# A change to a kernel

A Trainium2 kernel in raw Bass. Each change is traced through the code before it is run; then its result is given, and at the end why.

## The inputs

From the reference program:

~~~python
kernel_name = 'mk_adj_resnorm_d4_adj_64_10cda7'
~~~

The reference program's inputs, by name, type and shape:

~~~text
x: float32 [4096, 64]
adj: float32 [4096, 4096]
L0_gnn_weight: float32 [4, 64, 64]
L1_gnn_W_gat: float32 [64, 64]
L1_gnn_a_gat: float32 [128, 1]
L1_gnn_w_ih_e: float32 [192, 128]
L1_gnn_w_hh_e: float32 [192, 64]
L1_gnn_b_ih_e: float32 [192]
L1_gnn_b_hh_e: float32 [192]
L1_gnn_w_ih_n: float32 [192, 64]
L1_gnn_w_hh_n: float32 [192, 64]
L1_gnn_b_ih_n: float32 [192]
L1_gnn_b_hh_n: float32 [192]
L2_gnn_weight: float32 [64, 64]
L2_gnn_bias: float32 [64]
L3_gnn_weight: float32 [64, 64]
L3_gnn_bias: float32 [64]
~~~

## The kernel

This version passes the check below. Parts that the changes do not touch are left out, as marked.

~~~python
from contextlib import ExitStack
import numpy as np
import concourse.bass as bass
from concourse import mybir
ALU = mybir.AluOpType
ACT = mybir.ActivationFunctionType
AX_X = mybir.AxisListType.X
F32 = mybir.dt.float32
BF16 = mybir.dt.bfloat16
I16 = mybir.dt.int16
U8 = mybir.dt.uint8
P = 128
N = 4096
F = 64
NB = N // P
QC = 1024
NQ = N // QC
GB = 4
NS = NB // GB
HALF = 512
CB = QC // P
RING = 4
SLOTS = NQ * NS
# ... lines 24 to 38 left out
def adjacency_stack(nc, adjT, x, xT, cheb_w, gatWT, gat_a2, wieT, wheT, bie, bhe, winT, whnT, bin_, bhn,
                    w2, b2, w3, b3, out):
    adj_slots = adjT.rearrange("(g k p) (q c) -> p g k q c", k=GB, p=P, c=QC)
    codes_dram = nc.dram_tensor("codes", [SLOTS, 2, P, GB * HALF], U8, kind="Internal").ap()
    ctx = ExitStack()
    with ctx:
        def sb(name, shape, dt=F32):
            return ctx.enter_context(nc.sbuf_tensor(name, shape, dt))
        def sem(name):
            return ctx.enter_context(nc.semaphore(name))
        ps = ctx.enter_context(nc.psum_tensor("ps", [P, 8, HALF], F32))
# ... lines 50 to 52 left out
        Y = sb("Y", [P, NB, F])
# ... lines 54 to 59 left out
        stats = sb("stats", [P, 10, NB])
# ... lines 61 to 81 left out
        w3_sb = sb("w3_sb", [F, F])
# ... lines 83 to 87 left out
        def carve(words, reset=None):
# ... lines 89 to 92 left out
            assert at[0] <= WORK, at[0]
# ... lines 94 to 101 left out
        linked_in = sets[0][:, GB * HALF:2 * GB * HALF].bitcast(BF16).rearrange("p (q h c) -> p q h c", q=NQ, h=2)
        mask, later = (w[:, 0:GB * HALF].bitcast(BF16).rearrange("p (t k c) -> p t k c", t=2, k=GB) for w in sets)
        xT_parts = [w[0:F, GB * HALF:2 * GB * HALF] for w in sets]
        codes = carve(2 * GB * HALF // 4).bitcast(U8).rearrange("p (t k c) -> p t k c", t=2, k=GB)
# ... lines 106 to 108 left out
        assert at[0] <= WORK - 2 * GB * QC
# ... lines 110 to 119 left out
        h2T = carve(HALF)
# ... lines 121 to 132 left out
        U_COLS = 128
        KD = F + 5
        ROWS = 96
        fold_hi = carve(4 * HALF, 0).rearrange("p (i c) -> p i c", c=HALF)
        aggT = carve(N // 2)
        angles = carve(3 * QC).rearrange("p (u c) -> p u c", u=3)
        fold_odd = carve(8 * HALF).rearrange("p (i c) -> p i c", c=HALF)
        assert at[0] == 11 * QC
        U = carve(NB * U_COLS).rearrange("p (b f) -> p b f", f=U_COLS)
        U_E, U_POS, U_NEG, U_B, U_A = range(F, F + 5)
        dist_region = carve(N)
        UT = dist_region[0:ROWS, :]
        signs_w = dist_region[MOVE:MOVE + 3, 0:N // 2].bitcast(BF16)
        signs_m = dist_region[MOVE:MOVE + 3, N // 2:N].bitcast(BF16)
# ... lines 147 to 153 stand in the diff
        sums2_in = [turn_in[:]] * 3 + [x_moved_words[:, 0:QC]]
        points = ring[:, 1, 2:4, :].rearrange("p k c -> p (k c)").rearrange("p (b f) -> p b f", f=F)
        rooms = [fold_odd[:, 4 * i:4 * i + 4, :].rearrange("p i c -> p (i c)").rearrange("p (b f) -> p b f", f=F)
                 for i in range(2)]
        def strip(quad):
            return ring[:, 2 + quad % 2].rearrange("p k (t c) -> p (k t) c", c=HALF)
        def strip_part(quad, t):
            return ring[:, 2 + quad % 2].rearrange("p k (i t c) -> p t (k i) c", i=2, t=2)[:, t]
        def own_blocks(slot, s):
            first = slot[:, 0, s * GB * P:(s * GB + 1) * P]
            return bass.AP(first.tensor, first.offset, [first.ap[0], (QC + P, GB), (1, P)])
        UNITS = NQ * (NQ + 1) // 2 * CB
        TURN_OF = (0, 1, 4, 5, 2, 3, 6, 7)
        class Unit:
            def __init__(self, n, J, I, k):
                self.n, self.J, self.I, self.k = n, J, I, k if J == I else TURN_OF[k]
                k = self.k
                self.off = J != I
                self.rows = J * CB + k
# ... lines 173 to 175 left out
        off_left = [(J, I, k) for I in range(NQ) for J in range(I) for k in range(CB)]
        own_left = [(I, I, k) for I in range(NQ) for k in range(CB)]
        units, off_units, own_units = [], [], []
        for five in range(UNITS // 5):
            for kind in "OODOD" if five < UNITS // 5 - 1 else "OOODD":
                left, stream = (off_left, off_units) if kind == "O" else (own_left, own_units)
                u = Unit(len(units), *left.pop(0))
                u.place = len(stream)
                stream.append(u)
                units.append(u)
        for stream in (off_units, own_units):
            for u, before, after in zip(stream, [None] + stream, stream[1:] + [None]):
                u.first = not before or before.I != u.I
                u.last = not after or after.I != u.I
        ends = [u for u in units if u.last]
        for stream in (off_units, own_units):
            done = 0
            for u in stream:
                u.kept_before = done
                if u.last:
                    done = ends.index(u) + 1
        for u in units:
            u.sums = 4 if u.off else 5
            u.edges = ring[:, 0, u.place % 4, :] if u.off else ring[:, 1, u.place % 2, :]
        for u in off_units:
            u.offs = u.place
            u.quad = u.place // GB
            u.cols = slice(u.place % GB * P, (u.place % GB + 1) * P)
# ... lines 204 to 222 stand in the diff
            products_end.append(n - 1)
        def unit_at(n):
            return units[n] if 0 <= n < UNITS else None
        def off_at(n):
            u = unit_at(n)
            return u if u and u.off else None
        PAIRS = 2 * NS
        L2_TILES = [(Q, s) for part in ((0, 1, 2, 3), (4, 5), (6, 7)) for Q in (0, 1) for s in part]
        L2_TILES += [(Q, s) for Q in (2, 3) for s in range(NS)]
        def ends_at(Q):
            return L2_TILES.index((Q, NS - 1))
# ... lines 234 to 236 left out
        GROUPS = ((0, 1), (2,), (3,))
        ROOT_AT, SCALE_AT = (21, 29), (22, 30)
        ACT_ONLY = 12
        def wait_for_room(eng, i):
            if i == 1:
                eng.wait_ge(pair_used, 2 + 2 * (SLOTS - RING + 2))
            if i in (2, 3):
                eng.wait_ge(pair_used, 2 + 2 * SLOTS)
            if i >= DECAYS:
                eng.wait_ge(decay_used, i - DECAYS + 1)
# ... lines 247 to 284 left out
        part_made = [[sem(f"part{m}_made{l}") for m in range(3)] for l in (1, 2)]
# ... lines 286 to 315 left out
        decay_used = sem("decay_used")
# ... lines 317 to 336 left out
        root_made = sem("root_made")
        inv_made = sem("inv_made")
        sum_made = sem("sum_made")
        angle_made = sem("angle_made")
        g_made = sem("g_made")
        weighted = sem("weighted")
        gathered = sem("gathered")
# ... lines 344 to 350 stand in the diff
        mirror_added = sem("mirror_added")
        moved_made = sem("moved_made")
        moved_kept = sem("moved_kept")
        points_made = sem("points_made")
        scale_steps = sem("scale_steps")
        scales_made = sem("scales_made")
# ... lines 357 to 372 left out
        SCALE2_STEPS = 18
        NORM_SUMS = 5
        class Tile:
            def __init__(self, t):
                self.t = t
                self.p, rest = divmod(t, SLOTS)
# ... lines 379 to 387 left out
                self.ranked = self.t if self.p == 0 else self.t - SLOTS if self.p == 2 else None
                self.half = self.p // 2
                self.rows = ((0,), (1, 2), (3,))[self.p]
        tiles = [Tile(t) for t in range(3 * SLOTS)]
        turns0 = 3 * NQ
        held, last_use, in_slot = [None] * RING0, [-1] * RING0, [0] * RING0
        kept = set()
        for a in tiles:
            want = (a.q, a.g)
            if a.t % SLOTS == 0:
# ... lines 398 to 405 left out
            else:
                a.slot = held.index(want)
# ... lines 408 to 410 left out
            a.room = ring[:, a.slot] if a.slot < RING else spare[:, a.slot - RING]
# ... lines 412 to 419 left out
        def _(sp):
            def wait_for_last_use(t):
                sp.wait_ge(tile_multiplied, t + 1)
                sp.wait_ge(tile_masked, t + 1)
                if t >= SLOTS:
                    sp.wait_ge(tile_signed, min(t + 1 - SLOTS, SLOTS))
            for a in tiles:
# ... lines 427 to 430 left out
                sp.dma_start(a.room, adj_slots[:, a.g:a.g + 1, :, a.q:a.q + 1, :].rearrange(
# ... lines 432 to 444 left out
            for u in range(2):
                sp.wait_ge(codes_stored[u], SLOTS * 16)
# ... lines 447 to 451 left out
            sp.wait_ge(pair_used, 2 + 2 * (SLOTS - RING + 1))
# ... lines 453 to 458 left out
            def load_off(u):
                r = u.place // 2 % 2
                b = u.J * CB + u.k
                src = adj_slots[:, b // GB:b // GB + 1, b % GB:b % GB + 2, u.I:u.I + 1, :].rearrange(
                    "p a k b c -> p (a k) (b c)")
                sp.dma_start(ring[:, 0, 2 * r:2 * r + 2], src).then_inc(edges_in[0][r], 16)
            def load_own(u):
                src = adj_slots[:, u.rows // GB:u.rows // GB + 1, u.rows % GB, u.I:u.I + 1, :].rearrange(
                    "p a b c -> p (a b c)")
                sp.dma_start(u.edges, src).then_inc(edges_in[1][u.place % 2], 16)
            def load_strip(quad):
                J, I = units[quad_ends[quad]].J, units[quad_ends[quad]].I
                for t in range(2):
                    first = t * HALF + quad % 2 * 2 * P
                    src = adj_slots[:, I * 2:(I + 1) * 2, :, J:J + 1, first:first + 2 * P].rearrange(
                        "p g k b c -> p (g k) (b c)")
                    sp.dma_start(strip_part(quad, t), src).then_inc(strip_in[quad % 2], 16)
            for r in (2, 3):
                sp.wait_ge(pair_used, 2 + 2 * (SLOTS - RING + r + 1))
                load_strip(r - 2)
            wait_for_codes_read(SLOTS - 2)
            load_off(off_units[0])
            sp.wait_ge(decay_used, SLOTS - 2)
            for u in own_units[0:2]:
                load_own(u)
            wait_for_codes_read(SLOTS)
            load_off(off_units[2])
            turns = [(own_units[i - 2].n + 1, 0, i) for i in range(2, len(own_units))]
            turns += [(off_units[i - 3].n + 1, 1, i) for i in range(4, len(off_units), 2)]
            turns += [(quad_ends[q - 2] + 1, 2, q) for q in range(2, len(quad_ends))]
            for done, kind, i in sorted(turns):
                if kind == 0:
                    sp.wait_ge(gathered, done)
                    load_own(own_units[i])
                if kind == 1:
                    sp.wait_ge(gathered, done)
# ... lines 495 to 499 left out
        def _(pool):
            steps = [0]
            def step(ins):
                steps[0] += 1
                ins.then_inc(pool_steps, 1)
                pool.wait_ge(pool_steps, steps[0])
            def diagonal(ap, base, fill, width):
                step(nc.gpsimd.affine_select(out=ap, in_=ap, compare_op=ALU.not_equal, fill=fill, base=base,
                                             pattern=[[-1, width]], channel_multiplier=1))
# ... lines 509 to 534 left out
            for i in range(SLOTS):
# ... lines 536 to 539 left out
            def copy_last_signs(h):
                cols = slice(3 * QC + h * HALF, 3 * QC + (h + 1) * HALF)
                pool.wait_ge(ut_copied, 4 + h)
                nc.gpsimd.tensor_scalar(signs_w[:, cols], UT[F:F + 3, cols], -FAR / DIST_SCALE, None,
# ... lines 544 to 548 left out
            for u in units:
                pool.wait_ge(g_made, u.n + 1)
                if u.off:
# ... lines 552 to 555 left out
                if u.n in (LAST_AT + 3, LAST_AT + 5):
                    pool.wait_ge(weighted, u.n + 1)
                    copy_last_signs((u.n - LAST_AT - 3) // 2)
        @block.tensor
        def _(pe):
            def first(n):
# ... lines 562 to 566 left out
                for c in range(8):
                    b = n * 8 + c
                    part = xT_parts[n // 2][:, b % (NB // 2) * P:(b % (NB // 2) + 1) * P]
                    mm = nc.tensor.matmul(ps[:, 4 + n % 2, c * F:(c + 1) * F], part, w_first[:], start=True, stop=True)
                mm.then_inc(first_ready, 1)
            def att_weights():
                pe.wait_ge(first_read, 4)
                nc.tensor.matmul(ps[:, 4, 0:2], gatWT_sb[:], gat_a_sb[:], start=True, stop=True)
                nc.tensor.matmul(ps[:, 4, F:2 * F], w3_pick[:], w3_sb[:], start=True, stop=True)
                nc.tensor.matmul(ps[:, 5, 0:3 * F], gatWT_sb[:], winT_sb[:], start=True, stop=True).then_inc(
                    gat_ready, 1)
            def rank(a):
                u = a.ranked % 2
                for j in range(GB):
                    k = GB - 1 - j
                    bank = (2, 3, 6, 7)[k]
# ... lines 583 to 585 left out
                    nc.tensor.matmul(ps[:, bank, :], later_or_self[:], mask[:, u, k, :], start=True, stop=False)
                    mm = nc.tensor.matmul(ps[:, bank, :], minus_ones[:], later[:, u, j, :], start=False, stop=True)
                    if j % 2:
                        mm.then_inc(rank_ready, 1)
            def count(a):
                u = a.t % 2
                pe.wait_ge(tile_signed, a.t - SLOTS + 1)
                if a.s == 0:
                    if a.turn == NQ:
                        pe.wait_ge(codes_made, 2 * SLOTS)
                    else:
                        pe.wait_ge(counts_copied, a.turn - NQ)
                for h in range(2):
                    for k in range(GB):
                        mm = nc.tensor.matmul(ps[k * 32:(k + 1) * 32, 6 + h, :], ones[:],
                                              signs[:, u, k, h * HALF:(h + 1) * HALF], start=a.s == 0,
                                              stop=a.s == NS - 1)
                mm.then_inc(counts_made, 1)
            def turn(n):
                last = tiles[n * NS]
                pe.wait_ge(product_copied, 2 * (n + 1))
                for c in range(CB):
                    mm = nc.tensor.matmul(ps[:, last.banks + c // 4, (c % 4) * P:(c % 4 + 1) * P],
                                          turn_in[:, c * P:(c + 1) * P], turn_w[:, last.p, :], start=True, stop=True)
                mm.then_inc(turned, 1)
                if last.p == 1:
# ... lines 612 to 622 left out
            for a in tiles:
# ... lines 624 to 633 left out
                for pair in range(2):
                    for h in range(2):
                        start, stop = a.s == 0 and pair == 0, a.s == NS - 1 and pair == 1
                        cols = slice(h * HALF, (h + 1) * HALF)
                        for i in range(2):
                            k = 2 * pair + i
                            mm = nc.tensor.matmul(ps[i * F:(i + 1) * F, a.banks + h, :], rows_of(a, k),
                                                  a.room[:, k, cols], start=start, stop=stop)
# ... lines 642 to 644 left out
                if a.t == 2 * SLOTS:
                    pe.wait_ge(counts_copied, NQ)
                    pe.wait_ge(counts_read, NQ)
                if a.p == 1:
                    count(a)
                else:
                    rank(a)
                if 3 <= a.t < 7:
                    first(a.t - 3)
# ... lines 654 to 656 left out
            pe.wait_ge(row_added, 4 * SLOTS)
            pe.wait_ge(codes_made, 4 * SLOTS)
# ... lines 659 to 694 left out
            def hidden(n, blocks):
                pe.wait_ge(sums_weighted, n + 1)
                pe.wait_ge(scores_read, n + 1)
                for c in blocks:
                    bank, cols = 5 + c % 3, slice(c * P, (c + 1) * P)
                    if c >= 3:
                        pe.wait_ge(hid_read, n * CB + c - 2)
                    nc.tensor.matmul(ps[:, bank, :], hT[:, cols], w_hid[:].rearrange("p g n -> p (g n)"),
                                     start=True, stop=True)
                    nc.tensor.matmul(ps[:, bank, 0:3 * F], turn_in[:, cols], w_edge[:], start=False, stop=True,
                                     skip_group_check=True)
                    nc.tensor.matmul(ps[:, bank, 4 * F:7 * F], weighted_in[:, cols], w_att[:], start=False, stop=True,
                                     skip_group_check=True).then_inc(hid_ready, 1)
            def turn_rows(n):
# ... lines 709 to 711 left out
                for j in range(CB // 2):
                    two = Y[:, n * CB + 2 * j:n * CB + 2 * j + 2, :].rearrange("p c f -> p (c f)")
# ... lines 714 to 721 left out
            for q in range(NQ):
                for m in range(PAIRS):
# ... lines 724 to 742 left out
                    for i in range(2):
# ... lines 744 to 747 left out
                        for h in range(2):
                            cols = slice(h * HALF, (h + 1) * HALF)
# ... lines 750 to 755 left out
                            for t in range(3):
                                part = parts[:, g * GB + k, t * F:(t + 1) * F]
                                nc.tensor.matmul(ps[0:F, 2 + h, :], part, more[:, pair, i, cols],
                                                 start=start and t == 0, stop=stop and t == 2)
                                mm = nc.tensor.matmul(ps[F:P, 2 + h, :], part, less[:, pair, i, cols],
                                                      start=start and t == 0, stop=stop and t == 2)
                    mm.then_inc(pair_used, 1)
            def decayed(i):
# ... lines 764 to 775 left out
                for k in range(GB):
                    for h in range(2):
                        w = decay[i % DECAYS][:, k, h * HALF:(h + 1) * HALF].bitcast(BF16)
                        nc.tensor.matmul(ps[:, 2 * Q + h, :], parts2[:, s * GB + k, 0:2 * F], w,
                                         start=s == 0 and k == 0, stop=False)
                for k in (0, 2):
                    for h in range(2):
                        for t in range(2):
                            w = decay[i % DECAYS][:, k + t, h * HALF:(h + 1) * HALF].bitcast(BF16)
# ... lines 785 to 787 left out
                mm.then_inc(decay_used, 1)
# ... lines 789 to 795 left out
            def turn_nodes(n):
                pe.wait_ge(ext_ready, n + 1)
                for c in range(CB):
                    mm = nc.tensor.transpose(ps[:, 2 * n + c // 4, (c % 4) * P:(c % 4 + 1) * P], U[:, n * CB + c, :],
                                             ident[:])
                mm.then_inc(uv_ready, 1)
            def wait_for_copies(n):
                pe.wait_ge(ut_copied, n)
                pe.wait_ge(vt_copied, n)
                pe.wait_ge(vt_tail_copied, n)
# ... lines 806 to 812 stand in the diff
                    mm = nc.tensor.transpose(ps[:, 7, c * P:(c + 1) * P], U[:, 3 * CB + h * GB + c, :], ident[:])
                mm.then_inc(uv_ready, 1)
            turn_h(3)
            score(3)
            for i in range(3):
                decayed(i)
            spread_shares(3)
# ... lines 820 to 830 left out
            def distances(u):
                if u.first:
                    wait_for_copies(COPIED[u.I])
                if u.n >= 2:
                    pe.wait_ge(sum_made, u.n - 1)
                for h in range(2):
                    cols = slice(u.I * QC + h * HALF, u.I * QC + (h + 1) * HALF)
                    mm = nc.tensor.matmul(ps[:, u.banks + h, :], UT[:, u.rows * P:(u.rows + 1) * P], VT[:, cols],
                                          start=True, stop=True)
                mm.then_inc(dist_ready, 1)
            def push_apart(u):
                if u.first:
                    pe.wait_ge(signs_copied, 2 * min(u.I + 1, 3))
                if u.first and u.I == 3:
                    pe.wait_ge(last_signs_copied, 4)
                pe.wait_ge(prod_made, u.n + 1)
                for h in range(2):
                    cols = slice(u.I * QC + h * HALF, u.I * QC + (h + 1) * HALF)
                    mm = nc.tensor.matmul(ps[:, u.banks + h, :], signs_w[:, u.rows * P:(u.rows + 1) * P],
# ... lines 850 to 864 stand in the diff
                if h == 0:
                    pe.wait_ge(g_made, u.n + 1)
                if u.offs or h:
                    pe.wait_ge(mirror_weighted, 2 * u.offs + h)
                else:
                    pe.wait_ge(sum2_copied, 2 * NQ)
# ... lines 871 to 873 left out
                mm.then_inc(g_turned, 1)
            def gather(u):
                pe.wait_ge(weighted, u.n + 1)
                pe.wait_ge(points_made, 2 * (u.J + 1))
                if u.n == 0:
                    wait_for_copies(3)
# ... lines 880 to 885 stand in the diff
                mm.then_inc(gathered, 1)
            def mirror_products(quad, c):
                u = units[quad_ends[quad]]
                if c == 0:
                    pe.wait_ge(points_made, 2 * (u.I + 1))
                    pe.wait_ge(mirror_weighted, 2 * GB * (quad + 1))
# ... lines 892 to 898 stand in the diff
                                          start=c == 0, stop=c == CB - 1)
                if c == CB - 1:
                    mm.then_inc(mirrored, 1)
            for i in range(12, SLOTS - 1):
                decayed(i)
                if i in SUM_AT:
                    fold_sums(SUM_AT.index(i))
                if i in TURN_AT:
                    turn_nodes(TURN_AT.index(i))
                if i == SLOTS - 3:
                    distances(units[0])
            for n in range(LAST_PERIOD):
                if unit_at(n):
                    push_apart(units[n])
                if unit_at(n + 1):
                    distances(units[n + 1])
                if off_at(n - 2):
                    turn_g(units[n - 2], 1)
                if unit_at(n - 2):
                    gather(units[n - 2])
                for quad, c in products[n]:
                    mirror_products(quad, c)
                if off_at(n - 1):
                    turn_g(units[n - 1], 0)
                if n in MOVED_AT:
                    move_x(MOVED_AT.index(n))
                if n in (LAST_AT, LAST_AT + 2):
                    turn_last_nodes((n - LAST_AT) // 2)
                if n == 0:
                    decayed(SLOTS - 1)
# ... lines 929 to 931 left out
            pe.wait_ge(direct_added, len(ends))
            pe.wait_ge(mirror_added, len(quad_ends))
            for n in range(NQ):
                for j in range(GB):
                    for h in range(2):
                        cols = slice(n * HALF + j * P, n * HALF + (j + 1) * P)
                        mm = nc.tensor.matmul(ps[:, 2 * n + h, j * P:(j + 1) * P], aggT[h * F:(h + 1) * F, cols],
                                              spread[h * F:(h + 1) * F, :], start=True, stop=True)
                mm.then_inc(agg_turned, 1)
        def copy_product(act, n):
            last = tiles[n * NS]
# ... lines 943 to 945 left out
            nc.scalar.activation(turn_in[:, HALF:QC], ps[:, last.banks + 1, :], ACT.Copy).then_inc(product_copied, 1)
        def split_act(act):
            for t in range(NQ + 2):
                for m in range(3):
                    n = t - m
                    if 0 <= n < NQ:
# ... lines 952 to 956 left out
                        rest = (Y if m else X)[:, blocks, :]
# ... lines 958 to 963 left out
        def _(act):
# ... lines 965 to 982 left out
            put(w3_sb[:], w3)
            put(b2_sb[:], b2.broadcast_to([P, F]))
            put(b3_sb[:], b3.broadcast_to([P, F]))
            def make_codes(a):
# ... lines 987 to 989 left out
                for i, (bank, k) in enumerate(((6, 2), (2, 0))):
                    act.wait_ge(rank_ready, 2 * a.ranked + i + 1)
                    nc.scalar.activation(codes[:, u, k:k + 2, :].rearrange("p k c -> p (k c)"),
                                         ps[:, bank:bank + 2, :].rearrange("p k c -> p (k c)"), ACT.Relu,
# ... lines 994 to 997 left out
            def make_signs(a):
                u = a.t % 2
                waits_for_tile(act, a)
                if a.t - SLOTS >= 2:
                    act.wait_ge(counts_made, a.t - SLOTS - 1)
                else:
                    act.wait_ge(first_read, 5)
                    act.wait_ge(rank_ready, 2 * SLOTS)
                    act.wait_ge(linked_summed, NQ)
                nc.scalar.activation(signs[:, u].rearrange("p k c -> p (k c)"), a.room.rearrange("p k c -> p (k c)"),
# ... lines 1008 to 1024 left out
            for u in range(2):
                act.wait_ge(codes_stored[u], SLOTS * 16)
# ... lines 1027 to 1030 left out
            def copy_sums(n):
# ... lines 1032 to 1034 left out
                nc.scalar.activation(weighted_in[:, HALF:QC], ps[:, 1, :], ACT.Copy).then_inc(sums_copied[1], 1)
                nc.scalar.activation(turn_in[:, HALF:QC], ps[:, 3, :], ACT.Copy).then_inc(sums_copied[1], 1)
# ... lines 1037 to 1122 left out
            def copy_sums2(Q):
                act.wait_ge(decay_used, ends_at(Q) + 1)
# ... lines 1125 to 1128 left out
                nc.scalar.activation(sums2_in[Q][:, HALF:QC], ps[:, 2 * Q + 1, :], ACT.Copy).then_inc(sum2_copied, 1)
            def root2(g):
                quarters_in = GROUPS[g]
# ... lines 1132 to 1137 left out
            def copy_nodes(n):
# ... lines 1139 to 1141 left out
                nc.scalar.activation(UT[:, cols], banks[0:ROWS], ACT.Copy, scale=-2.0 * DIST_SCALE).then_inc(
# ... lines 1143 to 1179 left out
            for i in range(14, SLOTS):
                make_decays(i)
                if i in SUM_AT:
                    copy_sums2(SUM_AT.index(i))
                if i in ROOT_AT:
                    root2(ROOT_AT.index(i))
                if i - 1 in OUT_AT:
                    copy_nodes(OUT_AT.index(i - 1))
            def copy_last_nodes(h):
                act.wait_ge(vt_copied, 4 + h)
                cols = slice(3 * QC + h * HALF, 3 * QC + (h + 1) * HALF)
                nc.scalar.activation(UT[:, cols], ps[0:ROWS, 7, :], ACT.Copy, scale=-2.0 * DIST_SCALE).then_inc(
# ... lines 1192 to 1252 left out
            def square_rows(n):
                act.wait_ge(centred, n + 1)
                blocks = slice(n * CB, (n + 1) * CB)
                nc.scalar.activation(rooms[1][:, blocks, :], Y[:, blocks, :], ACT.Square).then_inc(far_squared, 1)
# ... lines 1257 to 1289 left out
        def _(dve):
            V = nc.vector
            def steps_on(s, base=0):
                n = [0]
                def step(ins):
                    n[0] += 1
                    ins.then_inc(s, 1)
                    dve.wait_ge(s, base + n[0])
                return step
            def norm_sums(n, squares):
                count = [0]
                def step(ins):
                    count[0] += 1
                    ins.then_inc(norm0_steps, 1)
                    dve.wait_ge(norm0_steps, (n - 1) * NORM_SUMS + count[0])
# ... lines 1305 to 1318 left out
            def norm_rows(l, n):
                blocks = slice(n * CB, (n + 1) * CB)
                V.tensor_tensor(X[:, blocks, :], Y[:, blocks, :],
                                stats[:, 5, blocks].unsqueeze(2).broadcast_to([P, CB, F]),
                                ALU.mult).then_inc(normed[l], 1)
# ... lines 1324 to 1360 left out
            def copy_product_dve(n):
                last = tiles[n * NS]
# ... lines 1363 to 1365 left out
                V.tensor_copy(turn_in[:, 0:HALF], ps[:, last.banks, :]).then_inc(product_copied, 1)
            def read_turned(n):
                last = tiles[n * NS]
                dve.wait_ge(turned, n + 1)
                turned_rows = ps[:, last.banks:last.banks + 2, :].rearrange("p a (c f) -> p (a c) f", f=2 * F)
                if last.p == 0:
                    V.tensor_copy(T1[:, last.blocks, :], turned_rows[:, :, 0:F])
                if last.p == 1:
                    V.scalar_tensor_tensor(T2[:, last.blocks, :], turned_rows[:, :, 0:F], 2.0, X[:, last.blocks, :],
# ... lines 1375 to 1379 left out
                V.tensor_tensor(Y[:, last.blocks, :], turned_rows[:, :, F:2 * F], Y[:, last.blocks, :],
                                ALU.add).then_inc(turn_read, 1)
                if last.p == 1:
                    dve.wait_ge(counts_turned, n - NQ + 1)
                    V.tensor_copy(degrees[:, last.blocks, :],
                                  ps[:, 2, 0:2 * CB].rearrange("p (c n) -> p c n", n=2)).then_inc(counts_read, 1)
                if last.p == 2:
                    dve.wait_ge(turn_read, n + 1)
                    norm_sums(last.q + 1, T1[:, last.blocks, :])
            rows_added = [0]
            def add_rows(a, k):
                edges = a.room[:, k, :]
# ... lines 1392 to 1399 left out
            def make_masks(a):
# ... lines 1401 to 1403 left out
                if n == SLOTS:
                    dve.wait_ge(counts_made, SLOTS)
                first = a.half * HALF
                V.tensor_scalar(mask[:, u], a.room[:, :, first:first + HALF], 0.0, None, ALU.not_equal).then_inc(
# ... lines 1408 to 1455 left out
            def split():
                for t in range(NQ + 1):
                    for m in range(2):
                        n = t - m
                        if 0 <= n < NQ:
# ... lines 1461 to 1464 left out
                            V.tensor_tensor(Y[:, blocks, :], (Y if m else X)[:, blocks, :],
# ... lines 1466 to 1469 left out
            def gate_step(n, first):
                count = [first]
                def step(ins):
                    count[0] += 1
                    ins.then_inc(gate_steps, 1)
                    dve.wait_ge(gate_steps, n * GATE_STEPS + count[0])
                return step
            def row_step(l, n, first):
                count = [first]
                def step(ins):
                    count[0] += 1
                    ins.then_inc(row_steps[l], 1)
                    dve.wait_ge(row_steps[l], n * (7 - l) + count[0])
                return step
            def copy_sums(n):
# ... lines 1485 to 1487 left out
                V.tensor_copy(weighted_in[:, 0:HALF], ps[:, 0, :]).then_inc(sums_copied[0], 1)
                V.tensor_copy(turn_in[:, 0:HALF], ps[:, 2, :]).then_inc(sums_copied[0], 1)
# ... lines 1490 to 1492 left out
            reset, update, new_in, new_hid = (hid[:, :, :, i * F:(i + 1) * F] for i in range(4))
# ... lines 1494 to 1521 left out
            def share_gate(n):
# ... lines 1523 to 1529 left out
                step(V.reciprocal(z[:, :, 1], z[:, :, 0]))
# ... lines 1531 to 1543 left out
            def update_gate(n):
# ... lines 1545 to 1548 left out
                step(V.scalar_tensor_tensor(new_hid, update, 1.0, new_hid, ALU.add, ALU.mult))
# ... lines 1550 to 1553 left out
            def end_gate(n):
# ... lines 1555 to 1558 left out
                V.tensor_tensor(Y[:, blocks, :], gate[:, :, 0, :], X[:, blocks, :], ALU.add).then_inc(layer1_sum, 1)
            def centre_rows(l, n):
# ... lines 1561 to 1563 left out
                step(V.tensor_reduce(stats[:, 0, blocks], Y[:, blocks, :], AX_X, ALU.add))
                step(V.tensor_scalar(stats[:, 1, blocks], stats[:, 0, blocks], 1.0 / F, None, ALU.mult))
                step(V.tensor_tensor(Y[:, blocks, :], Y[:, blocks, :],
                                     stats[:, 1, blocks].unsqueeze(2).broadcast_to(wide), ALU.subtract))
            def row_spread(l, n):
                step = row_step(l, n, 3)
                blocks = slice(n * CB, (n + 1) * CB)
                step(V.tensor_tensor(square_rooms[l], Y[:, blocks, :], Y[:, blocks, :], ALU.mult))
# ... lines 1572 to 1574 left out
            def scale_rows1(n):
# ... lines 1576 to 1578 left out
                step(V.reciprocal(stats[:, 5, blocks], stats[:, 4, blocks]))
                V.tensor_tensor(Y[:, blocks, :], Y[:, blocks, :],
# ... lines 1581 to 1643 left out
                wait_for_room(dve, i)
                V.tensor_scalar(decay[i % DECAYS][:, 2, :].rearrange("p (h c) -> p h c", h=2),
                                code_in[:, i % RING, :, 2, :], 128.0, None, ALU.mult).then_inc(decay_dve, 1)
            def copy_sums2(Q):
                dve.wait_ge(decay_used, ends_at(Q) + 1)
                if Q:
                    dve.wait_ge(sum2_turned, Q)
# ... lines 1651 to 1666 stand in the diff
                step(V.tensor_tensor(tmp, tmp, inv, ALU.mult))
                step(V.scalar_tensor_tensor(inv, tmp, 1.5, inv, ALU.add, ALU.mult))
                step(V.tensor_tensor(room2, total, inv, ALU.mult))
                step(V.tensor_tensor(norm2, room2, inv, ALU.mult))
# ... lines 1671 to 1677 stand in the diff
                step(V.tensor_scalar(U[:, blocks, U_POS], gap, 0.0, None, ALU.is_ge))
                step(V.tensor_scalar(U[:, blocks, U_NEG], gap, 0.0, None, ALU.is_lt))
                step(V.tensor_scalar(U[:, blocks, MOVE + 1], U[:, blocks, U_NEG], 0.5, None, ALU.mult))
# ... lines 1681 to 1690 stand in the diff
                              ps[0:F, 2 * n:2 * n + 2, :].rearrange("p h c -> p (h c)")).then_inc(vt_copied, 1)
            def copy_last_nodes(h):
                dve.wait_ge(uv_ready, 4 + h)
                V.tensor_copy(VT[0:F, 3 * QC + h * HALF:3 * QC + (h + 1) * HALF], ps[0:F, 7, :]).then_inc(vt_copied, 1)
            def read_sums2(Q):
                dve.wait_ge(sum2_turned, Q + 1)
                blocks = slice(Q * CB, (Q + 1) * CB)
                V.tensor_tensor(Y[:, blocks, :], ps[:, FOLD_BANKS[Q], :].rearrange("p (c f) -> p c f", f=F), Y[:, blocks, :],
                                ALU.add).then_inc(sum2_read, 1)
                dve.wait_ge(sum2_read, Q + 1)
                V.tensor_tensor(Y[:, blocks, :], Y[:, blocks, :], b2_sb[:].unsqueeze(1).broadcast_to(wide),
# ... lines 1702 to 1722 left out
            V.memset(U[:, :, F:U_COLS], 0.0).then_inc(ext_steps, 1)
# ... lines 1724 to 1727 left out
            for i in range(14, SLOTS):
                make_decays(i)
                if i in SUM_AT:
                    copy_sums2(SUM_AT.index(i))
                if i in READ_AT:
                    read_sums2(READ_AT.index(i))
                if i in SPREAD_AT:
                    row_spread(2, SPREAD_AT.index(i))
                if i in SCALE_AT:
                    scale2(SCALE_AT.index(i))
                if i in OUT_AT:
                    copy_nodes(OUT_AT.index(i))
            gap = stats[:, 7, :]
            gap = stats[:, 7, :]
# ... lines 1742 to 1744 left out
                                       ALU.max, ALU.mult).then_inc(prod_made, 1)
            def mirror_weights(u, h):
                dve.wait_ge(g_turned, 2 * u.offs + h + 1)
                if u.place % GB == 0 and h == 0:
                    dve.wait_ge(strip_in[u.quad % 2], (u.quad // 2 + 1) * 32)
                    if u.quad >= 2:
                        dve.wait_ge(mirrored, u.quad - 1)
# ... lines 1752 to 1792 stand in the diff
            make_points(0)
            for n in range(LAST_PERIOD):
                v = unit_at(n - 3)
                if v and v.last:
                    add_direct(v)
                if n - 1 in products_end[:-1]:
                    quad = products_end.index(n - 1)
                    add_mirror(quad, units[quad_ends[quad]])
# ... lines 1801 to 1805 left out
                if off_at(n - 2):
                    mirror_weights(units[n - 2], 0)
                u = unit_at(n)
                if u:
                    dve.wait_ge(root_made, u.n + 1)
                    dve.wait_ge(far_added, u.n + 1)
                    V.scalar_tensor_tensor(u.angle, ps[:, u.banks:u.banks + 2, :].rearrange("p h c -> p (h c)"), 0.0,
# ... lines 1813 to 1842 stand in the diff
            dve.wait_ge(normed[2], NQ)
            dve.wait_ge(scales_made, 1)
            step = steps_on(tail_steps)
            move, room = rooms
            def move_rows(n):
                blocks = slice(n * CB, (n + 1) * CB)
                sums = ps[:, 2 * n:2 * n + 2, :].rearrange("p h (c f) -> p (h c) f", f=2 * F)[:, :, 0:F]
                dve.wait_ge(agg_turned, n + 1)
                step(V.tensor_tensor(room[:, blocks, 0:F - 1], X[:, blocks, 1:F], sums[:, :, 0:F - 1], ALU.mult))
                step(V.tensor_scalar(room[:, blocks, F - 1:F], sums[:, :, F - 1:F], -0.5, None, ALU.mult))
                dve.sem_inc(sums_read, 1)
                step(V.tensor_reduce(stats[:, 0, blocks], room[:, blocks, :], AX_X, ALU.add))
                step(V.tensor_tensor(stats[:, 0, blocks], stats[:, 0, blocks], kx[:, blocks], ALU.mult))
# ... lines 1856 to 1860 left out
                V.tensor_tensor(move[:, blocks, :], move[:, blocks, :], Y[:, blocks, :], ALU.add).then_inc(move_made, 1)
            def sum_move(n):
                blocks = slice(n * CB, (n + 1) * CB)
                dve.wait_ge(move_squared, n + 1)
                step(V.tensor_reduce(stats[:, 1, blocks], room[:, blocks, :], AX_X, ALU.add))
# ... lines 1866 to 1869 left out
            def move_size(i):
                two = slice(2 * i * CB, 2 * (i + 1) * CB)
                size2, inv, ratio = (stats[:, j, two] for j in (1, 2, 5))
                dve.wait_ge(size_act, 3 * i + 2)
                step(V.tensor_tensor(ratio, size2, inv, ALU.mult))
                step(V.tensor_tensor(ratio, ratio, inv, ALU.mult))
                step(V.tensor_scalar(ratio, ratio, -0.5, 1.5, ALU.mult, ALU.add))
                step(V.tensor_tensor(inv, inv, ratio, ALU.mult))
                V.tensor_tensor(size2, size2, inv, ALU.mult).then_inc(size_ready, 1)
            def move_scale(i):
# ... lines 1880 to 1883 left out
                step(V.reciprocal(ratio, ratio))
# ... lines 1885 to 1887 left out
            def add_rows3(n):
                blocks = slice(n * CB, (n + 1) * CB)
                dve.wait_ge(move_made, n + 1)
                for b in range(n * CB, (n + 1) * CB):
                    ins = V.scalar_tensor_tensor(Y[:, b, :], move[:, b, :], stats[:, 5, b:b + 1], X[:, b, :],
                                                 ALU.mult, ALU.add)
                step(ins)
                step(V.tensor_reduce(stats[:, 9, blocks], Y[:, blocks, :], AX_X, ALU.add))
                step(V.tensor_scalar(stats[:, 9, blocks], stats[:, 9, blocks], 1.0 / F, None, ALU.mult))
                V.tensor_tensor(Y[:, blocks, :], Y[:, blocks, :],
                                stats[:, 9, blocks].unsqueeze(2).broadcast_to([P, CB, F]), ALU.subtract).then_inc(
                                    centred, 1)
            def sum_spread(n):
                blocks = slice(n * CB, (n + 1) * CB)
                dve.wait_ge(far_squared, n + 1)
                V.tensor_reduce(stats[:, 7, blocks], room[:, blocks, :], AX_X, ALU.add).then_inc(spread_summed, 1)
# ... lines 1904 to 1959 left out
~~~

## The check

Each version is built for the chip and then run in the instruction-level simulator with its race detector on. The run must end, and the outputs must be finite and agree with the reference within bounds. A version can fail by a data race, a semaphore race, a deadlock, NaN or inf, wrong values, a read of memory that it has not written, or a refusal by the build. The simulator fills memory that was never written with NaN and refuses most reads of bytes that still belong to an earlier tile.

## Change 1, to the kernel above

~~~diff
--- before.py
+++ after.py
@@ -147,7 +147,7 @@
         VT = carve(N)[0:ROWS, :]
         logs = [stage_words[:], carve(QC), turn_in[:]]
         kc, kx = stats[:, 4, :], stats[:, 6, :]
-        fold_lo = Y[:].rearrange("p b f -> p (b f)").rearrange("p (i c) -> p i c", c=HALF)
+        fold_lo = U[:, 0:2 * CB, :].rearrange("p b f -> p (b f)").rearrange("p (i c) -> p i c", c=HALF)
         folded = [(fold_odd[:, 0:4, :], fold_odd[:, 4:8, :]), (fold_lo, fold_hi)]
         x_moved_words = carve(NB * F)
         x_moved = x_moved_words.rearrange("p (b f) -> p b f", f=F)
@@ -204,19 +204,20 @@
         quad_ends = [u.n for u in off_units if u.place % GB == GB - 1]
         LAST_PERIOD = UNITS + 3
         COPIED = (1, 2, 3, 5)
-        MOVED_AT = (2, 3, 4, 10)
-        ROWS_AT = 4
-        LAST_AT = 6
-        POINTS_AT = [1, 8, 11]
+        MOVED_AT = [3] + [u.n + 3 for u in own_units if u.last and u.I < NQ - 1]
+        LAST_AT = 8
+        POINTS_AT = [4, 14, 32]
+        SCALES_AT = 48
+        ROWS_AT = 50
         products = [[] for _ in range(LAST_PERIOD)]
         products_end = []
         n = 0
         for quad, end in enumerate(quad_ends):
-            n = max(n, end + 3, MOVED_AT[-1] + 2)
+            n = max(n, end + 3, LAST_AT + 4)
             left = list(range(CB))
             while left:
                 turns = sum(units[i].off for i in (n - 1, n - 2) if i < UNITS)
-                room = len(left) if end == quad_ends[-1] else 3 if quad == 0 else 2 if turns == 2 else 1
+                room = len(left) if end == quad_ends[-1] else 3 if quad < 2 else 2 if turns == 2 else 1
                 products[n] += [(quad, c) for c in left[:room]]
                 left = left[room:]
                 n += 1
@@ -344,7 +345,6 @@
         g_turned = sem("g_turned")
         mirror_weighted = sem("mirror_weighted")
         mirrored = sem("mirrored")
-        sums_cleared = sem("sums_cleared")
         direct_added = sem("direct_added")
         edges_in = [[sem(f"edges_in{i}_{r}") for r in range(2)] for i in range(2)]
         strip_in = [sem(f"strip_in{r}") for r in range(2)]
@@ -806,7 +806,7 @@
             def turn_last_nodes(h):
                 if h == 0:
                     pe.wait_ge(ext_ready, NQ)
-                    pe.wait_ge(moved_kept, NQ - 1)
+                    pe.wait_ge(moved_kept, 1)
                 else:
                     wait_for_copies(4)
                 for c in range(GB):
@@ -850,15 +850,16 @@
                                           signs_m[:, cols], start=False, stop=True, skip_group_check=True)
                 mm.then_inc(far_added, 1)
             def move_x(n):
+                bank = 5 if n else 7
                 if n:
-                    pe.wait_ge(moved_kept, n)
+                    pe.wait_ge(direct_added, [u.n for u in ends].index(MOVED_AT[n] - 3) + 1)
                 else:
                     pe.wait_ge(sum2_read, NQ)
                 if n >= 2:
                     wait_for_copies(COPIED[n])
                 for c in range(CB):
                     b = n * CB + c
-                    mm = nc.tensor.matmul(ps[:, 7, c * F:(c + 1) * F], UT[0:F, b * P:(b + 1) * P], w3_sb[:],
+                    mm = nc.tensor.matmul(ps[:, bank, c * F:(c + 1) * F], UT[0:F, b * P:(b + 1) * P], w3_sb[:],
                                           start=True, stop=True)
                 mm.then_inc(moved_made, 1)
             def turn_g(u, h):
@@ -880,6 +881,8 @@
                     pe.wait_ge(signs_copied, 6)
                 if u.first and u.kept_before:
                     pe.wait_ge(direct_added, u.kept_before)
+                if u.first and not u.off and u.I:
+                    pe.wait_ge(moved_kept, u.I + 1)
                 for h in range(2):
                     mm = nc.tensor.matmul(ps[h * F:(h + 1) * F, u.sums, :], points[:, u.rows, :],
                                           u.edges[:, h * HALF:(h + 1) * HALF], start=u.first, stop=u.last)
@@ -892,7 +895,7 @@
                     if quad:
                         pe.wait_ge(mirror_added, quad)
                     else:
-                        pe.wait_ge(moved_kept, NQ)
+                        wait_for_copies(COPIED[3])
                 for t in range(2):
                     mm = nc.tensor.matmul(ps[t * F:(t + 1) * F, 7, 0:2 * P], points[:, u.I * CB + c, :],
                                           folded[quad % 2][c // 4][:, c % 4, t * 2 * P:(t + 1) * 2 * P],
@@ -1651,16 +1654,18 @@
                 else:
                     dve.wait_ge(hid_ready, NB)
                 V.tensor_copy(sums2_in[Q][:, 0:HALF], ps[:, 2 * Q, :]).then_inc(sum2_copied, 1)
-            def scale2(g):
-                count = [g * SCALE2_STEPS]
+            def scale2_step(done):
+                count = [done]
                 def step(ins):
                     count[0] += 1
                     ins.then_inc(scale2_steps, 1)
                     dve.wait_ge(scale2_steps, count[0])
-                blocks = slice(GROUPS[g][0] * CB, (GROUPS[g][-1] + 1) * CB)
-                tmp, total, var, room2, inv, norm2, gap, row_scale = (
-                    stats[:, i, blocks] for i in (0, 2, 3, 4, 5, 6, 7, 9))
-                u_a, u_b = U[:, blocks, U_A], U[:, blocks, U_B]
+                return step
+            def blocks_of(g):
+                return slice(GROUPS[g][0] * CB, (GROUPS[g][-1] + 1) * CB)
+            def scale2_roots(g):
+                step, blocks = scale2_step(g * SCALE2_STEPS), blocks_of(g)
+                tmp, total, var, room2, inv, norm2, gap = (stats[:, i, blocks] for i in (0, 2, 3, 4, 5, 6, 7))
                 dve.wait_ge(root2_made, 2 * (g + 1))
                 dve.wait_ge(ext_steps, 1)
                 step(V.scalar_tensor_tensor(tmp, inv, -0.5, var, ALU.mult, ALU.mult))
@@ -1671,7 +1676,11 @@
                 step(V.tensor_scalar(gap, norm2, -1.0, 1.0, ALU.mult, ALU.add))
                 step(V.scalar_tensor_tensor(room2, gap, -1.0, gap, ALU.mult, ALU.max))
                 step(V.tensor_scalar(room2, room2, TINY_GAP, None, ALU.max))
-                step(V.reciprocal(u_a, room2))
+                step(V.reciprocal(U[:, blocks, U_A], room2))
+            def scale2_words(g):
+                step, blocks = scale2_step(g * SCALE2_STEPS + 9), blocks_of(g)
+                inv, norm2, gap, row_scale = (stats[:, i, blocks] for i in (5, 6, 7, 9))
+                u_a, u_b = U[:, blocks, U_A], U[:, blocks, U_B]
                 step(V.tensor_tensor(row_scale, inv, u_a, ALU.mult))
                 step(V.tensor_tensor(u_b, norm2, u_a, ALU.mult))
                 step(V.tensor_tensor(U[:, blocks, U_E], u_b, u_a, ALU.add))
@@ -1681,10 +1690,15 @@
                 step(V.tensor_scalar(U[:, blocks, MOVE + 2], U[:, blocks, U_POS], 0.5, None, ALU.mult))
                 step(V.tensor_scalar(U[:, blocks, MOVE + 3], u_a, -0.5, None, ALU.mult))
                 step(V.tensor_scalar(U[:, blocks, MOVE + 4], u_b, -0.5, None, ALU.mult))
+            def scale2_rows(g):
                 for n in GROUPS[g]:
                     rows = slice(n * CB, (n + 1) * CB)
                     V.tensor_tensor(U[:, rows, 0:F], Y[:, rows, :],
                                     stats[:, 9, rows].unsqueeze(2).broadcast_to(wide), ALU.mult).then_inc(ext_ready, 1)
+            def scale2(g):
+                scale2_roots(g)
+                scale2_words(g)
+                scale2_rows(g)
             def copy_nodes(n):
                 dve.wait_ge(uv_ready, n + 1)
                 V.tensor_copy(VT[0:F, n * QC:(n + 1) * QC],
@@ -1752,41 +1766,48 @@
                 V.tensor_tensor(folded[u.quad % 2][h][:, :, u.cols], ps[:, 6, :].rearrange("p (b c) -> p b c", c=P),
                                 strip(u.quad)[:, h * GB:(h + 1) * GB, u.cols], ALU.mult).then_inc(mirror_weighted, 1)
             sums_added = [0, 0]
+            summed = set()
             def wait_for_sums():
-                dve.wait_ge(sums_cleared, 1)
                 for added, times in zip((direct_added, mirror_added), sums_added):
                     if times:
                         dve.wait_ge(added, times)
+            def add_sums(part, width, bank):
+                sums = aggT[:, part * 2 * P:part * 2 * P + width]
+                parts_in = {part, part + width // (2 * P) - 1}
+                if parts_in & summed:
+                    assert parts_in <= summed
+                    return V.tensor_tensor(sums, sums, bank, ALU.add)
+                summed.update(parts_in)
+                return V.tensor_copy(sums, bank)
             def add_direct(u):
                 dve.wait_ge(gathered, u.n + 1)
                 wait_for_sums()
-                sums = aggT[:, u.I * HALF:(u.I + 1) * HALF]
-                V.tensor_tensor(sums, sums, ps[:, u.sums, :], ALU.add).then_inc(direct_added, 1)
+                add_sums(2 * u.I, HALF, ps[:, u.sums, :]).then_inc(direct_added, 1)
                 sums_added[0] += 1
             def add_mirror(quad, u):
                 dve.wait_ge(mirrored, quad + 1)
                 wait_for_sums()
-                first = u.J * HALF + quad % 2 * 2 * P
-                sums = aggT[:, first:first + 2 * P]
-                V.tensor_tensor(sums, sums, ps[:, 7, 0:2 * P], ALU.add).then_inc(mirror_added, 1)
+                add_sums(2 * u.J + quad % 2, 2 * P, ps[:, 7, 0:2 * P]).then_inc(mirror_added, 1)
                 sums_added[1] += 1
             def keep_moved(n):
                 dve.wait_ge(moved_made, n + 1)
                 V.tensor_copy(x_moved[:, n * CB:(n + 1) * CB, :].rearrange("p c f -> p (c f)"),
-                              ps[:, 7, :]).then_inc(moved_kept, 1)
+                              ps[:, 5 if n else 7, :]).then_inc(moved_kept, 1)
             def make_points(n):
                 blocks = slice(n * CB, (n + 1) * CB)
                 dve.wait_ge(ext_ready, n + 1)
                 V.tensor_tensor(points[:, blocks, 0:F - 1], U[:, blocks, 1:F],
                                 U[:, blocks, 0:1].broadcast_to([P, CB, F - 1]), ALU.subtract).then_inc(points_made, 1)
                 V.tensor_copy(points[:, blocks, F - 1:F], U[:, blocks, U_E:U_E + 1]).then_inc(points_made, 1)
+                V.tensor_copy(kc[:, blocks], U[:, blocks, U_A]).then_inc(scale_steps, 1)
             def make_scales():
-                step = steps_on(scale_steps)
+                step = steps_on(scale_steps, NQ)
+                dve.wait_ge(scale_steps, NQ)
                 step(V.tensor_scalar(kx, edge_sum[:], 1e-8, None, ALU.max))
                 step(V.reciprocal(stats[:, 0, :], kx))
                 step(V.tensor_scalar(kx, gap, MIN_NORM, -0.5, ALU.max, ALU.mult))
                 step(V.tensor_tensor(kx, kx, stats[:, 0, :], ALU.mult))
-                step(V.tensor_tensor(kc, kx, U[:, :, U_A], ALU.mult))
+                step(V.tensor_tensor(kc, kc, kx, ALU.mult))
                 step(V.tensor_tensor(kc, kc, gap, ALU.mult))
                 V.tensor_scalar(kc, kc, -DIST_SCALE, None, ALU.mult).then_inc(scales_made, 1)
             multiply(units[0])
@@ -1813,30 +1834,32 @@
                                            u.angle, ALU.max, ALU.add).then_inc(sum_made, 1)
                 if unit_at(n + 1):
                     multiply(units[n + 1])
+                if off_at(n - 2):
+                    mirror_weights(units[n - 2], 1)
                 if n == 0:
                     copy_sums2(NQ - 1)
                 if n == 1:
                     copy_nodes(2)
+                if n == 2:
                     read_sums2(NQ - 1)
-                if n == 2:
+                if n == 3:
                     row_spread(2, NQ - 1)
-                if n == 3:
-                    dve.wait_ge(decay_used, SLOTS)
-                    V.memset(aggT[:], 0.0).then_inc(sums_cleared, 1)
                 if n == 5:
-                    scale2(2)
-                if ROWS_AT <= n < ROWS_AT + NQ:
-                    norm_rows(2, n - ROWS_AT)
+                    scale2_roots(2)
+                if n == 6:
+                    scale2_words(2)
+                if n == 7:
+                    scale2_rows(2)
                 if n - 1 in MOVED_AT:
                     keep_moved(MOVED_AT.index(n - 1))
                 if n in (LAST_AT + 1, LAST_AT + 3):
                     copy_last_nodes((n - LAST_AT) // 2)
                 if n in POINTS_AT:
                     make_points(POINTS_AT.index(n) + 1)
-                if n == POINTS_AT[-1] + 2:
+                if n == SCALES_AT:
                     make_scales()
-                if off_at(n - 2):
-                    mirror_weights(units[n - 2], 1)
+                if ROWS_AT <= n < ROWS_AT + NQ:
+                    norm_rows(2, n - ROWS_AT)
             add_mirror(len(quad_ends) - 1, units[quad_ends[-1]])
             dve.wait_ge(direct_added, len(ends))
             dve.wait_ge(mirror_added, len(quad_ends))
~~~

### Trace

1. The diff in order.
   - `fold_lo` moves from `Y` to `U[:, 0:2*CB, :]`.
   - Schedule constants change: MOVED_AT, LAST_AT 8, POINTS_AT [4,14,32], SCALES_AT 48, ROWS_AT 50, and the products table.
   - `sums_cleared` goes.
   - `turn_last_nodes(0)` waits for `moved_kept` 1.
   - `move_x` uses bank 5 for n>0 and waits on `direct_added`.
   - `gather` of own units gains a `moved_kept` wait.
   - The first mirror product waits on copies.
   - `scale2` is split in three.
   - `aggT` takes its first values by copy, with no memset.
   - `keep_moved` reads bank 5 or 7.
   - `make_points` saves U_A in `kc`, and `make_scales` starts from base NQ.
   - The DVE period is reordered.

2. Unit numbers. Off place p has n = 5(p//3)+(0,1,3)[p%3], and own place p has n = 5(p//2)+(2,4)[p%2]. The last five is OOODD. `ends` is 11 (off I=1), 19 (own 0), 38 (off 2), 39 (own 1), 59 (own 2), 77 (off 3), 79 (own 3). So MOVED_AT = [3,22,42,62]. The quad ends are 5,11,18,25,31,38,45,51,58,65,71,77.

3. Is U dead when `fold_lo` takes it? 16 blocks × 128 = 2048 words = 4 × 512, so the shape holds. The first write is quad 1, unit 6, `mirror_weights(units[6],0)` at DVE n=8. `make_points(0)` runs before the loop and `make_points(1)` at n=4, both earlier on the DVE queue. PE's `turn_nodes(0)` and `(1)` precede the turn whose `g_turned` DVE awaits. `turn_last_nodes` and `make_points(2)`, `(3)` read blocks 16 to 31 only. The old read of all U_A in `make_scales` is replaced by `kc`. No printed reader of blocks 0 to 15 remains. ACT and Pool parts are left out.

4. Is `kc` (stats row 4) overwritten? `room2` is also row 4, but per group. Groups 0 and 1 finish before the loop, and `scale2_roots(2)` at n=5 touches blocks 24 to 31, whose `kc` is written at n=32. `scale_steps` gets four increments, `make_scales` at 48 waits for 4, and its steps then wait for 5 upward. The counts agree.

5. `scale2` steps: roots have 1 + 4 + 4 = 9, and words have 3 + 3 + 3 = 9 starting at base+9. The total of 18 matches SCALE2_STEPS. `inv` and `row_scale` stay intact between n=5 and n=7. `ext_ready` reaches 4 at DVE n=7, and PE asks for it at n=8.

6. Bank 5 sharing. `move_x(1)` at PE 22 waits `direct_added` 2, given by `add_direct(units[19])` at the start of DVE 22, whose `gathered` 20 came at PE 21. The next own unit is n=22, gathered at PE 24 after `moved_kept` 2 from DVE 23. For 42, `direct_added` 4 comes at DVE 42, and unit 42 is gathered at PE 44 after `moved_kept` 3. For 62, the wait is 5 from DVE 62, and unit 62 is gathered at PE 64 with `moved_kept` 4. The sets do not overlap, and each `first` gather uses start=True. The Trainium skill says `first_mm` clears a whole bank's bits on the quadrants the matmul writes, which is harmless for `move_x` because bank 5 has no open group when it writes.

7. Bank 7. `move_x(0)` at PE 3 waits `sum2_read` 4, now from DVE 2. DVE 2 needs `g_turned` 2 and dist 4, both issued in PE 2. It is kept at DVE 4. Last nodes write at PE 8 and 10, copied at DVE 9 and 11. Products start at PE 12 after `wait_for_copies(5)`. Could the UT or VT-tail counts depend on a later period? Pool's last-sign copy at unit 13 would be too late if it fed the tail count. The analogous wait for 4 at LAST_AT+2 against Pool's LAST_AT+3 would already block the passing schedule, so Pool's sign copy is not that source. The ACT copy position is left out.

8. Products. Quad 0 takes 12 to 14 (3,3,2) and quad 1 takes 15 to 17. Then the quads end at 27, 34, 41, 47, 54, 61, 67, 74, 80, and quad 11 falls at 81, below LAST_PERIOD 83. The reuse waits hold: quad 2's first unit (DVE 15) needs `mirrored` 1, from PE 14. Quad 3 (DVE 22) needs PE 17. Quad 4 (DVE 28) needs PE 27. Quad 6 (DVE 42) needs PE 41. Quad 11 (DVE 75) needs PE 74. Each is one period ahead at least, so no cycle.

9. Points. J=1 off units begin at n=26 and quad 0's I=1 product at PE 12, with DVE 4 supplying 4. I=2 products at PE 21 need 6, from DVE 14. Own J=2 starts at unit 42. I=3 products at PE 48 need 8, from DVE 32. All are supplied earlier.

10. Does `aggT` get a copy before every add, with no part-summed pair? DVE 14: off I=1, parts {2,3}, copy. DVE 15: quad 0, part 0, copy. DVE 18: quad 1, part 1, copy. DVE 22: own 0, parts {0,1}, add. DVE 41: off I=2, {4,5}, copy. DVE 42 and 62: adds. Quads 10 and 11 (J=2) come later, adds. DVE 80: off I=3, {6,7}, copy. DVE 82: own 3, add. The assertion never fires and all eight parts are filled.

11. The removed block carried `decay_used >= SLOTS`. Was it guarding `aggT` or `fold_hi`? `copy_sums2(3)` at DVE 0 waits `ends_at(3)+1` = 32, the same count, so the order remains.

12. DVE reorder. `mirror_weights(n-2,1)` needs `turn_g(n-2,1)` of PE n, which needs `prod_made` and `sum_made` from DVE n-1, plus `mirror_weighted` from the start of DVE n. Moving it earlier releases PE sooner.

13. `row_spread(2,3)` slips from DVE 2 to DVE 3, and `norm_rows` to 50 to 53. `Y` is no longer overwritten by folds, and the tail waits `normed[2]`. ACT's place for `root2(2)` and any hidden wait on `normed[2]` are left out. A hang there would need an ACT position that no printed line shows.

14. Weighing: the riskiest new access is the bank 5 write by `move_x`, closed by the `direct_added` index and the `moved_kept >= u.I + 1` wait. The `U` reuse is closed by POINTS_AT[0]=4 with DVE's own `scale2_steps` waits at 5 and 6 before DVE 8, by the `g_turned` wait for PE's reads, and by the saved `kc`. The residual risk lies in unprinted ACT lines, mainly a hang. The forecast is a pass.

Verdict before the run: it passes the check (chance of passing: 77 in 100).

### Result

The version passed the check. It also gave the right result on a Trainium2 chip.

## Why change 1 passed

A near version deadlocked:

~~~text
DeadlockException: Deadlock detected!
simulate(): machine quiescent with 16 timeline(s) still parked — deadlock:
  Core 0: DVE waits for PE, PE waits for DVE.
  Core 0: DVE is stuck at I-13417 (TensorTensor, kernel.py:1766): mirrored (Sem222) is 0 and must be >= 1. PE I-6925 (Matmult, kernel.py:900) would add 1, but comes 10 instructions after I-6913, where PE is stuck; 11 more instructions would add to it.
  Core 0: PE is stuck at I-6913 (Matmult, kernel.py:873): mirror_weighted (Sem221) is 16 and must be >= 17. DVE I-13417 (TensorTensor, kernel.py:1766) would add 1, but DVE is stuck at it; 79 more instructions would add to it.
[cut]
~~~

From that version to this one:

~~~diff
--- before.py
+++ after.py
@@ -206,6 +206,6 @@
         COPIED = (1, 2, 3, 5)
         MOVED_AT = [3] + [u.n + 3 for u in own_units if u.last and u.I < NQ - 1]
-        LAST_AT = 9
-        POINTS_AT = [5, 14, 32]
+        LAST_AT = 8
+        POINTS_AT = [4, 14, 32]
         SCALES_AT = 48
         ROWS_AT = 50
@@ -1845,9 +1845,9 @@
                 if n == 3:
                     row_spread(2, NQ - 1)
+                if n == 5:
+                    scale2_roots(2)
                 if n == 6:
-                    scale2_roots(2)
+                    scale2_words(2)
                 if n == 7:
-                    scale2_words(2)
-                if n == 8:
                     scale2_rows(2)
                 if n - 1 in MOVED_AT:
~~~

The place that the near version broke is the reuse of quad 0's `folded` room by quad 2. Off place 8 is unit 13, so `mirror_weights(units[13], 0)` runs in DVE period 15 and waits for `mirrored` 1. In PE period 15, `turn_g(units[13], 1)` stands before `mirror_products` and waits for `mirror_weighted` 2*8 + 1 = 17, which that same DVE instruction gives. Quad 0's last product must therefore be issued by PE period 14.

`n = max(n, end + 3, LAST_AT + 4)` with `LAST_AT = 8` starts quad 0 at 12. The 3, 3, 2 split ends it at 14. `POINTS_AT[0]` = 4 supplies its points in time.

The near version had `LAST_AT = 9`: products in 13, 14, 15. The last two stood behind `turn_g` in period 15. Its message shows exactly this: DVE at `mirrored` 0, needing 1; PE at `mirror_weighted` 16, needing 17; the increment of `mirrored` later on PE's own queue. The rule comes from the code and the message: an increment placed behind a wait on an in-order queue cannot satisfy what that wait depends on.

The other reuses hold too: quads 3 to 11 find their `mirrored` increment at least one PE period earlier, as close as PE 27 for DVE 28 and PE 74 for DVE 75.

The trace in hindsight. The forecast was right. Step 8 decided it: quad 0 in 12 to 14, and "quad 2's first unit (DVE 15) needs `mirrored` 1, from PE 14". The recount gives the same periods for all twelve quads. Step 8 did not spell out that a product in PE 15 would be too late because `turn_g` comes first there, and step 14 ranked the bank 5 write above this one-period margin. Steps 3, 7 and 13 rested partly on left-out lines (ACT's and Pool's places, the source of the VT-tail count). The simulator's pass settles those doubts about hangs and ordering for this version; the chip run gave the right result.

To carry over. When a constant shifts a software-pipelined schedule across two in-order queues, find every reuse of each double-buffered room and check that its releasing increment does not stand behind a wait on its own queue that depends on that reuse; being within the same period is not enough.
